# Setup-phase ordering of a two-stage pipelined gated attention and fp8 MLP kernel: Pool constants, separator helper, staging-buffer waits

A Trainium2 kernel in raw Bass, reviewed for correctness before it was run.

## The reference

~~~python
import numpy as np
import jax
import jax.numpy as jnp
def _softmax(x, axis=-1):
    return jax.nn.softmax(x, axis=axis)
def _gelu(x):
    return jax.nn.gelu(x, approximate=True)
def _silu(x):
    return jax.nn.silu(x)
def _sigmoid(x):
    return jax.nn.sigmoid(x)
def _layernorm(x, axis=-1, eps=1e-05):
    m = jnp.mean(x, axis=axis, keepdims=True)
    v = jnp.var(x, axis=axis, keepdims=True)
    return (x - m) / jnp.sqrt(v + eps)
def _scatter_add(tgt, idx, src, axis=0):
    return tgt.at[idx].add(src)
def _segment_sum(src, seg, n):
    return jax.ops.segment_sum(src, seg, n)
kernel_name = 'mk_flamingo_gated_d1_seqx_r4_79ccb0'
def setup_inputs(seed: int=0):
    np.random.seed(seed)
    _w = jnp.asarray
    def _rec_inputs():
        import jax
        import jax.numpy as jnp
        _rk = jax.random.key(seed)
        x = 7.22e-05 + 1 * jax.random.normal(jax.random.fold_in(_rk, 1), (16, 256, 512), jnp.float32)
        _lenS = 256 - jax.random.randint(jax.random.fold_in(_rk, 7), (16,), 0, max(1, 256 // 4) + 1, jnp.int32)
        _lenS2 = 256 - jax.random.randint(jax.random.fold_in(_rk, 8), (16,), 0, max(1, 256 // 4) + 1, jnp.int32)
        _ctx_512P = jax.random.normal(jax.random.fold_in(_rk, 11), (16, 16, 128), jnp.float32)
        _ctx_512c = jax.random.dirichlet(jax.random.fold_in(_rk, 511), 0.3 * jnp.ones((16,), jnp.float32), (16, 256))
        _ctx_512t = jnp.einsum('bsk,bkd->bsd', _ctx_512c, _ctx_512P)
        _ctx_512t = _ctx_512t * jax.lax.rsqrt(jnp.mean(jnp.square(_ctx_512t)) + 1e-12) * 0.953939
        ctx_512 = -0.000514642 + 1.00011 * (_ctx_512t + 0.3 * jax.random.normal(jax.random.fold_in(_rk, 611), (16, 256, 128), jnp.float32))
        _g = jax.random.normal(jax.random.fold_in(_rk, 9001), (2, 1), jnp.float32)
        _g = jnp.sign(_g) * jnp.maximum(jnp.abs(_g), 1.0) + (_g == 0) * 1.0
        g_xattn = _g[0]
        g_ffn = _g[1]
        return (x, ctx_512, g_xattn, g_ffn)
    x, ctx_512, g_xattn, g_ffn = _rec_inputs()
    def _L0_xattn_setup():
        import jax, jax.numpy as jnp
        import numpy as np
        B, S, H, NH, L = (2, 512, 512, 16, 128)
        HD = H // NH
        key = jax.random.key(seed)
        k1, k2, k3, k4, k5 = jax.random.split(key, 5)
        scale = 0.02
        return {'q': jax.random.normal(k1, (B, S, H), dtype=jnp.float32), 'latent_kv': jax.random.normal(k2, (B, S, L), dtype=jnp.float32), 'Wq': jax.random.normal(k3, (H, H), dtype=jnp.float32) * scale, 'Wkv_expand': jax.random.normal(k4, (2 * H, L), dtype=jnp.float32) * scale, 'Wout': jax.random.normal(k5, (H, H), dtype=jnp.float32) * scale}
    _L0_xattn_all = _L0_xattn_setup()
    _L0_xattn_in = {k: v for k, v in _L0_xattn_all.items() if k in ('Wq', 'Wkv_expand', 'Wout')}
    del _L0_xattn_all
    def _L0_ffn_setup():
        import jax, jax.numpy as jnp
        import numpy as np
        FP8_MAX = 448.0
        GLOBAL_DIV = 448.0 * 6.0
        def _fp8(x):
            return x.astype(jnp.float8_e4m3fn).astype(jnp.float32)
        def _reorder_quantize_x(x, idx):
            scale = jnp.max(jnp.abs(x)) / GLOBAL_DIV
            xr = (x / scale)[:, idx]
            scale_x = jnp.max(jnp.abs(xr), axis=1, keepdims=True) / FP8_MAX
            qx = _fp8(xr / scale_x)
            return (qx, scale_x, scale)
        def _qlinear(qx, scale_x, scale, W, idx, out_idx=None):
            Wr = W[:, idx]
            w_scale = jnp.max(jnp.abs(Wr), axis=1, keepdims=True) / FP8_MAX
            qw = _fp8(Wr / w_scale)
            y = qx * scale_x @ (qw * w_scale).T * scale
            if out_idx is not None:
                y = y[:, out_idx]
            return y
        key = jax.random.key(seed)
        ks = jax.random.split(key, 6)
        B, S, H, I = (2, 256, 512, 1408)
        return {'x': jax.random.normal(ks[0], (B, S, H), jnp.float32), 'w_gate': jax.random.normal(ks[1], (I, H), jnp.float32) * 0.02, 'w_up': jax.random.normal(ks[2], (I, H), jnp.float32) * 0.02, 'w_down': jax.random.normal(ks[3], (H, I), jnp.float32) * 0.02, 'up_reorder_index': jax.random.permutation(ks[4], jnp.arange(H, dtype=jnp.int64)), 'down_reorder_index': jax.random.permutation(ks[5], jnp.arange(I, dtype=jnp.int64))}
    _L0_ffn_all = _L0_ffn_setup()
    _L0_ffn_in = {k: v for k, v in _L0_ffn_all.items() if k in ('w_gate', 'w_up', 'w_down', 'up_reorder_index', 'down_reorder_index')}
    del _L0_ffn_all
    return {'x': x, 'ctx_512': ctx_512, 'g_xattn': g_xattn, 'g_ffn': g_ffn, 'L0_xattn_Wq': _L0_xattn_in['Wq'], 'L0_xattn_Wkv_expand': _L0_xattn_in['Wkv_expand'], 'L0_xattn_Wout': _L0_xattn_in['Wout'], 'L0_ffn_w_gate': _L0_ffn_in['w_gate'], 'L0_ffn_w_up': _L0_ffn_in['w_up'], 'L0_ffn_w_down': _L0_ffn_in['w_down'], 'L0_ffn_up_reorder_index': _L0_ffn_in['up_reorder_index'], 'L0_ffn_down_reorder_index': _L0_ffn_in['down_reorder_index']}
def reference(x, ctx_512, g_xattn, g_ffn, L0_xattn_Wq, L0_xattn_Wkv_expand, L0_xattn_Wout, L0_ffn_w_gate, L0_ffn_w_up, L0_ffn_w_down, L0_ffn_up_reorder_index, L0_ffn_down_reorder_index):
    import jax
    import jax.numpy as jnp
    def _L0_xattn_ref(q, latent_kv, Wq, Wkv_expand, Wout):
        import jax, jax.numpy as jnp
        import numpy as np
        B, S, H, NH, L = (2, 512, 512, 16, 128)
        HD = H // NH
        b, sq, _ = q.shape
        sk = latent_kv.shape[1]
        qp = q @ Wq.T
        kv = latent_kv @ Wkv_expand.T
        k, v = jnp.split(kv, 2, axis=-1)
        qh = qp.reshape(b, sq, NH, HD).transpose(0, 2, 1, 3)
        kh = k.reshape(b, sk, NH, HD).transpose(0, 2, 1, 3)
        vh = v.reshape(b, sk, NH, HD).transpose(0, 2, 1, 3)
        inv_sqrt_d = 1.0 / jnp.sqrt(jnp.float32(HD))
        scores = jnp.einsum('bhqd,bhkd->bhqk', qh, kh) * inv_sqrt_d
        causal = jnp.tril(jnp.ones((sq, sk), dtype=bool))
        scores = jnp.where(causal, scores, jnp.finfo(scores.dtype).min)
        attn = jax.nn.softmax(scores, axis=-1)
        out = jnp.einsum('bhqk,bhkd->bhqd', attn, vh)
        out = out.transpose(0, 2, 1, 3).reshape(b, sq, H)
        return out @ Wout.T
    def _L0_ffn_ref(x, w_gate, w_up, w_down, up_reorder_index, down_reorder_index):
        import jax, jax.numpy as jnp
        import numpy as np
        FP8_MAX = 448.0
        GLOBAL_DIV = 448.0 * 6.0
        def _fp8(x):
            return x.astype(jnp.float8_e4m3fn).astype(jnp.float32)
        def _reorder_quantize_x(x, idx):
            scale = jnp.max(jnp.abs(x)) / GLOBAL_DIV
            xr = (x / scale)[:, idx]
            scale_x = jnp.max(jnp.abs(xr), axis=1, keepdims=True) / FP8_MAX
            qx = _fp8(xr / scale_x)
            return (qx, scale_x, scale)
        def _qlinear(qx, scale_x, scale, W, idx, out_idx=None):
            Wr = W[:, idx]
            w_scale = jnp.max(jnp.abs(Wr), axis=1, keepdims=True) / FP8_MAX
            qw = _fp8(Wr / w_scale)
            y = qx * scale_x @ (qw * w_scale).T * scale
            if out_idx is not None:
                y = y[:, out_idx]
            return y
        B, S, H = x.shape
        xf = x.reshape(B * S, H)
        qx, sx, sc = _reorder_quantize_x(xf, up_reorder_index)
        g = _qlinear(qx, sx, sc, w_gate, up_reorder_index, out_idx=down_reorder_index)
        u = _qlinear(qx, sx, sc, w_up, up_reorder_index, out_idx=down_reorder_index)
        t = jax.nn.silu(g) * u
        qt, st, sct = _reorder_quantize_x(t, down_reorder_index)
        y = _qlinear(qt, st, sct, w_down, down_reorder_index)
        return y.reshape(B, S, H)
    x = x + jnp.tanh(g_xattn[0]) * _L0_xattn_ref(_layernorm(x, axis=-1), ctx_512, L0_xattn_Wq, L0_xattn_Wkv_expand, L0_xattn_Wout)
    x = x + jnp.tanh(g_ffn[0]) * _L0_ffn_ref(_layernorm(x, axis=-1), L0_ffn_w_gate, L0_ffn_w_up, L0_ffn_w_down, L0_ffn_up_reorder_index, L0_ffn_down_reorder_index)
    return x
_drawn_inputs = setup_inputs
def setup_inputs(seed=0):
    import zlib
    import numpy as np
    out = dict(_drawn_inputs(seed))
    spreads = {}
    factors = {'L0_xattn_Wq': 31.636}
    for name, (base, spread) in spreads.items():
        noise = np.random.default_rng([zlib.crc32(name.encode()), seed]).standard_normal(out[name].shape)
        drawn = base * np.exp(spread * noise) if base else spread * noise
        out[name] = jnp.asarray(drawn.astype(out[name].dtype))
    for name, factor in factors.items():
        out[name] = (out[name] * factor).astype(out[name].dtype)
    return out
~~~

## The kernel before

This version failed with a data race:

~~~text
RaceCondition: Serialization hazard (Pool instruction with Q7 core 6 writing SBUF partitions 96-111 then Pool instruction with Q7 core 0 writing SBUF partitions 96-111): the earlier instruction is Pool instruction #10 and engine Pool is only synchronized with Pool instructions through #4 when the current instruction issues; two Q7 cores both reading, or both writing, the same 16 SBUF partitions at the same time can corrupt data and hang the Pool engine (seen on trn2 hardware). Make the Pool engine wait for the earlier instruction's completion before it issues the current one.
Earlier instruction:
I-304 :  PL Memset out=[dt.float32@minus_half_set:[[2, 128], [1, 2]]] mode=Const constant=3204448256  update:S[s_const]++1
Current instruction:
I-305 :  PL Memset out=[dt.bfloat16@Q4_set+393216:[[4096, 32], [1, 4096]]] mode=Const constant=0  update:S[s_const]++1
~~~

Parts that the change does not touch are left out, as marked.

~~~python
from contextlib import ExitStack
import concourse.bass as bass
from concourse import mybir
P = 128
FP8_MAX = 448.0
ROUND_FLOOR = 1.5 * 2.0**-6
ROUND_LIFT = 2.0**20
LN_EPS = 1e-5
MASKED = -3.3e38
F32 = mybir.dt.float32
BF16 = mybir.dt.bfloat16
U32 = mybir.dt.uint32
ALU = mybir.AluOpType
ACT = mybir.ActivationFunctionType
AX = mybir.AxisListType
class Progress:
    def __init__(self, sem, steps):
        self.sem = sem
        self.steps = list(steps)
        self.at = 0
    def done(self, instruction, step):
        assert self.steps[self.at % len(self.steps)] == step, (step, self.steps[self.at % len(self.steps)])
        self.at += 1
        instruction.then_inc(self.sem, 1)
    def wait(self, eng, step, b):
        value = b * len(self.steps) + self.steps.index(step) + 1
        if isinstance(value, int) and value <= 0:
            return
        eng.wait_ge(self.sem, value)
class Loads:
    def __init__(self, sem, n):
        self.sem = sem
        self.n = n
    def started(self, dma):
        dma.then_inc(self.sem, 16)
    def wait(self, eng, b):
        value = (b + 1) * (16 * self.n)
        if isinstance(value, int) and value <= 0:
            return
        eng.wait_ge(self.sem, value)
def names(prefix, n):
    return [f"{prefix}{i}" for i in range(n)]
def gated_block_kernel(nc, x, ctx_in, g_x, g_f, w_q, w_kv, w_out, w_gate, w_up, w_down, down_index, out):
    NB, S, H = x.shape
    L = ctx_in.shape[2]
    I = w_gate.shape[0]
    HD = 32
    NH = H // HD
    TT = S // P
    KT = H // P
    IT = I // P
    G = P // HD
    NC = NH // 2
    SCALE = float(HD) ** -0.5
    assert (TT, L, KT * P, IT * P) == (2, P, H, I) and KT == 4 and G == 4
    with ExitStack() as stack:
        def sb(name, shape, dt=F32):
            return stack.enter_context(nc.sbuf_tensor(name, shape, dt))
        def sem(name):
            return stack.enter_context(nc.semaphore(name))
        att = [stack.enter_context(nc.psum_tensor(f"att{i}", [P, 1024], F32)) for i in range(2)]
        wk = [stack.enter_context(nc.psum_tensor(f"wk{i}", [P, 512], F32)) for i in range(2)]
        ff = [stack.enter_context(nc.psum_tensor(f"ff{i}", [P, 512], F32)) for i in range(2)]
# ... lines 64 to 86 left out
        cin = sb("cin", [P, TT, L])
        xres = sb("xres", [P, TT, H])
        bn = sb("bn", [P, TT, 6])
        mv = sb("mv", [P, TT, 2])
        var_eps = sb("var_eps", [P, TT])
        rstd = sb("rstd", [P, TT])
        xn = sb("xn", [P, TT, H])
        xTh = sb("xTh", [P, KT, S], BF16)
        xTl = sb("xTl", [P, KT, S], BF16)
        cTh = sb("cTh", [P, S], BF16)
        cTl = sb("cTl", [P, S], BF16)
        kh = sb("kh", [P, KT, S], BF16)
        kl = sb("kl", [P, KT, S], BF16)
        qh = sb("qh", [P, KT, S], BF16)
        ql = sb("ql", [P, KT, S], BF16)
        V = sb("V", [P, TT, H])
        Q4 = sb("Q4", [P, NH, S], BF16)
        K4 = sb("K4", [P, NH, S], BF16)
        mx = sb("mx", [P, TT, NH])
        m_parts = sb("m_parts", [P, 3, TT * NH], BF16)
        m_rest = sb("m_rest", [P, 2, TT * NH])
        mT = sb("mT", [3 * TT * NH, P], BF16)
        PT = sb("PT", [P, NC, 768])
        O = sb("O", [P, KT, S])
        rsum = sb("rsum", [P, S])
        R = sb("R", [P, KT, S])
        oh = sb("oh", [P, KT, S], BF16)
        ol = sb("ol", [P, KT, S], BF16)
        x1 = sb("x1", [P, TT, H])
        bn2 = sb("bn2", [P, TT, 6])
        mv2 = sb("mv2", [P, TT, 2])
        var_eps2 = sb("var_eps2", [P, TT])
        rstd2 = sb("rstd2", [P, TT])
        amax = sb("amax", [P, TT])
        ainv = sb("ainv", [P, TT])
        sx = sb("sx", [P, TT])
        T = sb("T", [P, IT, S])
        dq = sb("dq", [P, 2, IT, S], BF16)
        tmax = sb("tmax", [P, 2, S])
        tm = sb("tm", [P, TT])
        tinv = sb("tinv", [P, TT])
        st = sb("st", [P, TT])
        ob = sb("ob", [P, TT, H])
        raw_a = sb("raw_a", [P, IT * H])
        carved = [0]
        def carve(a, n, dt=F32):
            words = a * n * (2 if dt == BF16 else 4) // 4
            at, carved[0] = carved[0], carved[0] + words
            part = raw_a[:, at:at + words]
            part = part.bitcast(dt) if dt == BF16 else part
            return part.rearrange("p (a n) -> p a n", a=a)
        cx = carve(TT, H)
        dx = carve(TT, H, BF16)
        qx = carve(TT, H, BF16)
        qxT = carve(KT, S, BF16)
        gs = carve(2, S)
        sl = carve(2, S)
        yb = carve(TT, H)
        spread = carve(TT, P)
        spread2 = carve(TT, P)
        sxb = raw_a[:, carved[0]:carved[0] + S]
        tinvb = raw_a[:, carved[0] + S:carved[0] + 2 * S]
        assert carved[0] + 2 * S <= IT * H
        raw_q = PT[:, :, :].rearrange("p c n -> p (c n)")[:, 0:KT * H].rearrange("p (m h) -> p m h", m=KT)
        raw_kv = xn[:, :, :].rearrange("p t h -> p (t h)").rearrange("p (m l) -> p m l", l=L)
        raw_o = raw_a[:, 0:KT * H].rearrange("p (m h) -> p m h", m=KT)
        raw_gate = raw_a[:, :]
        raw_up = PT[:, :, :].rearrange("p c n -> p (c n)")[:, 0:IT * H]
        raw_down = raw_a[:, :]
        wd = T[:, :, :].bitcast(BF16).rearrange("p i s -> p (i s)")
        wq8 = dq[:, :, :, :].rearrange("p a i s -> p (a i s)")
        s_const = sem("s_const")
        s_index = sem("s_index")
        s_gates = sem("s_gates")
        s_raw = [sem(f"s_raw_{n}") for n in ("q", "kv", "o", "gate", "up", "down")]
        peW = Progress(sem("peW"), ["g"] + names("a", 10))
        actW = Progress(sem("actW"), ["tanh"] + names("a", 10))
        dveW = Progress(sem("dveW"), names("a", 10))
        w_steps = [s + str(j) for j in range(3) for s in ("mx", "rc", "iv", "sc", "x", "d", "y", "q")]
        dveF = Progress(sem("dveF"), w_steps + ["spread", "dsc"])
        peF = Progress(sem("peF"), names("t", 18) + ["sc"])
        actF = Progress(sem("actF"), ["abs0", "abs1"] + names("t", 6) + ["abs2"] + [f"t{n}" for n in range(6, 18)])
        load_x = Loads(sem("load_x"), 2)
        load_res = Loads(sem("load_res"), 1)
        stack_k = Loads(sem("stack_k"), 12)
        stack_q = Loads(sem("stack_q"), 13)
        stack_m = Loads(sem("stack_m"), 6)
        store = Loads(sem("store"), 1)
        proj = ["xT0", "xT1", "cT", "k0", "k1", "v0", "v1", "q0", "q1"]
        peA = Progress(sem("peA"), proj + names("S", NC) + ["mT", "ST0", "ST1", "ST2", "PV0", "ST3", "ST4", "PV1",
                                                            "ST5", "ST6", "PV2", "ST7", "PV3", "sum", "wo0", "wo1"])
        peB = Progress(sem("peB"), ["qxT", "sxb"] + names("gu", IT) + ["amT", "invb", "dn0", "dn1"])
        dveP = Progress(sem("dveP"), ["st0", "st1", "ag0", "ag1", "xn0", "xn1"])
        dveA = Progress(sem("dveA"), ["xT0", "xT1", "cT", "k0", "k1", "q0", "q1"]
                        + [f"mx{c}{h}" for c in range(NC) for h in "ab"]
                        + ["m1", "r1", "m2", "m3", "rc"] + names("sh", KT) + ["on", "ol", "x1_0", "x1_1"])
        dveB = Progress(sem("dveB"), ["st0", "st1", "ag0", "ag1", "c0", "c1", "am", "sx0", "sx1", "rc", "iv", "x0", "x1",
                                      "d", "y", "q", "sp0", "sp1"]
                        + mlp_steps(IT) + ["mt", "st_a", "st_b", "rc2", "iv2", "sq0", "sq1", "X", "D", "Y", "Q", "y0", "y1"])
        actA = Progress(sem("actA"), proj + ["mT", "e0", "e1", "e2", "O0", "e3", "e4", "O1", "e5", "e6", "O2", "e7", "O3", "oh"])
        actB = Progress(sem("actB"), ["absx", "qxT", "sxb"] + names("silu", IT) + ["invb", "absT"])
        poolP = Progress(sem("poolP"), ["ve", "rs"])
        poolA = Progress(sem("poolA"), [f"sel{c}{h}" for c in range(NC) for h in "ab"])
        poolB = Progress(sem("poolB"), ["ve", "rs", "o0", "o1"])
        wk_uses = proj + ["mT", "PV0", "PV1", "PV2", "PV3", "sum", "wo0", "wo1"]
        wk_freed = {n: (dveA, n) for n in proj if n[0] != "v"}
        wk_freed |= {"v0": (actA, "v0"), "v1": (actA, "v1"), "mT": (actA, "mT"), "sum": (dveA, "rc")}
        wk_freed |= {f"PV{g}": (actA, f"O{g}") for g in range(KT)} | {f"wo{t}": (dveA, f"x1_{t}") for t in range(TT)}
        ff_uses = ["qxT", "sxb"] + names("gu", IT) + ["amT", "invb", "dn0", "dn1"]
        ff_freed = {"qxT": (actB, "qxT"), "sxb": (actB, "sxb"), "amT": (dveB, "mt"), "invb": (actB, "invb"),
                    "dn0": (dveB, "y0"), "dn1": (dveB, "y1")} | {f"gu{n}": (dveB, f"t{n}") for n in range(IT)}
        def bank(banks, uses, freed, use, eng=None, b=None):
            n = uses.index(use)
            if eng is not None:
                before = uses[n - 2]
                before, lag = (uses[n - 2], 0) if n >= 2 else (uses[len(uses) - 1 - n], 1)
                progress, step = freed[before]
                progress.wait(eng, step, b - lag)
            return banks[n % 2]
        assert len(wk_uses) % 2 == 1 and len(ff_uses) % 2 == 1
        def wkb(use, eng=None, b=None):
            return bank(wk, wk_uses, wk_freed, use, eng, b)
        def ffb(use, eng=None, b=None):
            return bank(ff, ff_uses, ff_freed, use, eng, b)
        N_CONST = 9 + 3 + KT
        def apart(eng):
            eng.wait_ge(s_const, N_CONST)
        block = stack.enter_context(nc.Block())
        def pipeline(eng, iteration):
            iteration(1, 0, None)
            iteration(2, 1, 0)
            with eng.Fori(2, NB - 1) as i:
                iteration(i + 1, i, i - 1)
            iteration(None, NB - 1, NB - 2)
            iteration(None, None, NB - 1)
        @block.sync
        def _(sp):
            def load(b):
                dveP.wait(sp, "xn1", b - 1)
                load_x.started(sp.dma_start(xin[:, :, :], x[b].rearrange("(t p) h -> p t h", p=P)))
                peA.wait(sp, "cT", b - 1)
                load_x.started(sp.dma_start(cin[:, :, :], ctx_in[b].rearrange("(t p) l -> p t l", p=P)))
            sp.dma_start(gates[0:1, 0:1], g_x.rearrange("(a n) -> a n", a=1)).then_inc(s_gates, 16)
            sp.dma_start(gates[0:1, 1:2], g_f.rearrange("(a n) -> a n", a=1)).then_inc(s_gates, 16)
            sp.dma_start(raw_kv, w_kv.rearrange("(m p) l -> p m l", p=P)).then_inc(s_raw[1], 16)
            sp.dma_start(raw_q, w_q.rearrange("(m p) h -> p m h", p=P)).then_inc(s_raw[0], 16)
            sp.dma_start(raw_o, w_out.rearrange("(m p) h -> p m h", p=P)).then_inc(s_raw[2], 16)
            load(0)
            def iteration(p, a, b):
                if a is not None:
                    Q5 = Q4[:, :, :].rearrange("p (g j) s -> p g j s", j=G)
                    K5 = K4[:, :, :].rearrange("p (g j) s -> p g j s", j=G)
                    peA.wait(sp, "ST7", a - 1)
                    actA.wait(sp, "k1", a)
                    dveA.wait(sp, "k1", a)
                    for r, part in enumerate((kh, kh, kl)):
                        for j in range(G):
                            stack_k.started(sp.dma_start(K5[HD * r:HD * r + HD, :, j, :], part[HD * j:HD * j + HD, :, :]))
                    stack_q.started(sp.dma_start(Q4[96:99, :, :], K4[99:102, :, :]))
                    actA.wait(sp, "q1", a)
                    dveA.wait(sp, "q1", a)
                    for r, part in enumerate((qh, ql, qh)):
                        for j in range(G):
                            stack_q.started(sp.dma_start(Q5[HD * r:HD * r + HD, :, j, :], part[HD * j:HD * j + HD, :, :]))
                    dveA.wait(sp, "x1_1", a - 1)
                    load_res.started(sp.dma_start(xres[:, :, :], x[a].rearrange("(t p) h -> p t h", p=P)))
                if p is not None:
                    load(p)
                if a is not None:
                    actA.wait(sp, "mT", a)
                    for r in range(3):
                        for t in range(TT):
                            rows = mT[(r * TT + t) * NH:(r * TT + t + 1) * NH, :]
                            stack_m.started(sp.dma_start(Q4[96 + r:97 + r, :, t * P:(t + 1) * P], rows))
                if b is not None:
                    poolB.wait(sp, "o1", b)
                    store.started(sp.dma_start(out[b].rearrange("(t p) h -> p t h", p=P), ob[:, :, :]))
            iteration(1, 0, None)
            dveF.wait(sp, "y0", 0)
            sp.dma_start(raw_down.rearrange("p (m i) -> p m i", m=KT), w_down.rearrange("(m p) i -> p m i", p=P))\
                .then_inc(s_raw[5], 16)
            iteration(2, 1, 0)
            with sp.Fori(2, NB - 1) as i:
                iteration(i + 1, i, i - 1)
            iteration(None, NB - 1, NB - 2)
            iteration(None, None, NB - 1)
            store.wait(sp, NB - 1)
        @block.gpsimd
        def _(pool):
            n_const = [0]
            def const(instruction, wait=False):
                instruction.then_inc(s_const, 1)
                n_const[0] += 1
                if wait:
                    pool.wait_ge(s_const, n_const[0])
            const(pool.memset(ident[:, :], 0.0))
            const(pool.memset(identb[:, :], 0.0))
            const(pool.memset(causal4[:, :, :], 0.0))
            const(pool.memset(ones[:, :], 1.0))
            const(pool.memset(pick[:, :, :], 0.0))
            const(pool.memset(minus_half[:, :], -0.5))
            const(pool.memset(Q4[96:128, :, :], 0.0))
            const(pool.memset(K4[96:128, :, :], 0.0), wait=True)
            const(pool.memset(K4[96:99, :, :], 1.0))
            for m in (ident, identb):
                const(pool.affine_select(out=m[:, :], in_=m[:, :], compare_op=ALU.not_equal, fill=1.0,
                                         base=0, pattern=[[-1, P]], channel_multiplier=1))
            const(pool.affine_select(out=causal4[:, :, :], in_=causal4[:, :, :], compare_op=ALU.is_ge, fill=MASKED,
                                     base=0, pattern=[[0, 4], [-1, P]], channel_multiplier=1))
            for g in range(KT):
                const(pool.memset(pick[:, g, :].rearrange("p (a b) -> p a b", b=4)[:, :, g:g + 1], 1.0))
            pool.dma_start(index[:, :], down_index.rearrange("(i p) -> p i", p=P), allow_slow_non_contiguous=True)\
                .then_inc(s_index, 16)
            pool.wait_ge(s_index, 16)
            peW.wait(pool, "a9", 0)
            for i in range(IT):
                pool.indirect_dma_start(
                    out=raw_gate[:, i * H:(i + 1) * H], out_offset=None, in_=w_gate[:, :],
                    in_offset=bass.IndirectOffsetOnAxis(ap=index[:, i:i + 1], axis=0)).then_inc(s_raw[3], 16)
            def iteration(p, a, b):
                if b is not None:
                    dveB.wait(pool, "ag1", b)
                    apart(pool)
                    poolB.done(pool.tensor_scalar(var_eps2[:, :], mv2[:, :, 1], LN_EPS, None, ALU.add), "ve")
                    poolB.wait(pool, "ve", b)
                    poolB.done(pool.tensor_tensor(rstd2[:, :], var_eps2[:, :], minus_half[:, :], ALU.pow), "rs")
                if a is not None:
                    for c in range(NC):
                        actA.wait(pool, f"e{c}", a)
                        apart(pool)
                        for h, view in (("a", PT[:, c, 0:512].rearrange("p (h s) -> p h s", s=S)[:, :, 0:P]),
                                        ("b", PT[:, c, 512:768].rearrange("p (h s) -> p h s", s=P))):
                            poolA.done(pool.affine_select(out=view, in_=view, compare_op=ALU.is_ge, fill=0.0, base=0,
                                                          pattern=[[0, 2], [1, P]], channel_multiplier=-1), f"sel{c}{h}")
                if p is not None:
                    pool_ln(p)
                if b is not None:
                    store.wait(pool, b - 1)
                    for t in range(TT):
                        dveB.wait(pool, f"y{t}", b)
                        poolB.done(pool.tensor_tensor(ob[:, t, :], yb[:, t, :], x1[:, t, :], ALU.add), f"o{t}")
            def pool_ln(p):
                dveP.wait(pool, "ag1", p)
                apart(pool)
                poolP.done(pool.tensor_scalar(var_eps[:, :], mv[:, :, 1], LN_EPS, None, ALU.add), "ve")
                poolP.wait(pool, "ve", p)
                poolP.done(pool.tensor_tensor(rstd[:, :], var_eps[:, :], minus_half[:, :], ALU.pow), "rs")
            pool_ln(0)
            iteration(1, 0, None)
            peA.wait(pool, "sum", 0)
            for i in range(IT):
                pool.indirect_dma_start(
                    out=raw_up[:, i * H:(i + 1) * H], out_offset=None, in_=w_up[:, :],
                    in_offset=bass.IndirectOffsetOnAxis(ap=index[:, i:i + 1], axis=0)).then_inc(s_raw[4], 16)
            iteration(2, 1, 0)
            with pool.Fori(2, NB - 1) as i:
                iteration(i + 1, i, i - 1)
            iteration(None, NB - 1, NB - 2)
            iteration(None, None, NB - 1)
        ring = [wk[0], wk[1], ff[0], ff[1]]
        w_parts = [(WkvTh[:, 512 * j:512 * j + 512], WkvTl[:, 512 * j:512 * j + 512]) for j in range(2)]
        w_parts += [(WqTh[:, k, :], WqTl[:, k, :]) for k in range(KT)]
        w_parts += [(WoTh[:, k, :], WoTl[:, k, :]) for k in range(KT)]
        def mlp_weights():
            for j in range(3):
                for i in range(0, IT, 2):
                    yield j, i, min(2, IT - i)
        @block.tensor
        def _(pe):
            pe.wait_ge(s_const, N_CONST)
            pe.wait_ge(s_gates, 32)
            peW.done(pe.matmul(att[0][:, 0:2], ones[0:1, :], gates[0:1, :], start=True, stop=True), "g")
            for n in range(10):
                if n in (0, 2, 6):
                    pe.wait_ge(s_raw[{0: 1, 2: 0, 6: 2}[n]], 16)
                if n >= 4:
# ... lines 363 to 409 left out
            def scores(b, c):
# ... lines 411 to 418 left out
                pe.matmul(w[:, 0:512], identb[:, :], causal4[:, :, :].rearrange("p a k -> p (a k)"),
                          start=True, stop=False, skip_group_check=True)
                for h in range(2):
                    q0, q1 = Q4[:, 2 * c + h, 0:P], Q4[:, 2 * c + h, P:S]
                    k0, k1 = K4[:, 2 * c + h, 0:P], K4[:, 2 * c + h, P:S]
                    pe.matmul(w[:, h * P:(h + 1) * P], q0, k0, start=False, stop=True, skip_group_check=True)
                    pe.matmul(w[:, (2 + h) * P:(3 + h) * P], q1, k1, start=False, stop=True, skip_group_check=True)
                    last = pe.matmul(w[:, (4 + h) * P:(5 + h) * P], q1, k0, start=True, stop=True)
                peA.done(last, f"S{c}")
            def shifted(b, c):
# ... lines 429 to 435 left out
                for h in range(2):
                    head = 2 * c + h
                    pe.matmul(w[:, h * S:(h + 1) * S], K4[:, head, 0:P], Q4[:, head, :], start=True, stop=True)
                    last = pe.matmul(w[:, (4 + h) * P:(5 + h) * P], K4[:, head, P:S], Q4[:, head, P:S], start=True, stop=True)
                peA.done(last, f"ST{c}")
            def weighted(b, g):
# ... lines 442 to 445 left out
                for t in range(TT):
                    for j in range(G):
                        c, h = 2 * g + j // 2, j % 2
                        p = PT[:, c, h * S:(h + 1) * S] if t == 0 else PT[:, c, (4 + h) * P:(5 + h) * P]
                        last = pe.matmul(w[HD * j:HD * j + HD, t * P:S], V[:, t, (G * g + j) * HD:(G * g + j + 1) * HD], p,
                                         start=(t == 0), stop=(t == TT - 1), skip_group_check=True)
                peA.done(last, f"PV{g}")
            def sums(b):
                w = wkb("sum", pe, b)
                for g in range(KT):
                    for t in range(TT):
                        for j in range(G):
                            c, h = 2 * g + j // 2, j % 2
                            p = PT[:, c, h * S:(h + 1) * S] if t == 0 else PT[:, c, (4 + h) * P:(5 + h) * P]
                            last = pe.matmul(w[HD * j:HD * j + HD, t * P:S], pick[:, g, :], p, start=(g == 0 and t == 0),
                                             stop=(g == KT - 1 and t == TT - 1), skip_group_check=True)
                peA.done(last, "sum")
            def projected(b, t):
# ... lines 464 to 470 left out
            def mlp_in(b):
# ... lines 472 to 479 left out
                for t in range(TT):
                    last = pe.matmul(w[:, t * P:(t + 1) * P], spread[:, t, :], ident[:, :], start=True, stop=True)
                peB.done(last, "sxb")
            def gate_up(b, n):
# ... lines 484 to 497 left out
            def row_inv(b):
                dveB.wait(pe, "sq1", b)
                w = ffb("invb", pe, b)
                for t in range(TT):
                    last = pe.matmul(w[:, t * P:(t + 1) * P], spread2[:, t, :], ident[:, :], start=True, stop=True)
                peB.done(last, "invb")
            def down(b, t):
# ... lines 505 to 541 left out
            for n, (j, i, k) in enumerate(mlp_weights()):
                if i == 0:
                    dveF.wait(pe, f"q{j}", 0)
                if n >= 2:
                    actF.wait(pe, f"t{n - 2}", 0)
# ... lines 547 to 556 left out
                peF.done(last, f"t{n}")
            dveF.wait(pe, "spread", 0)
            actF.wait(pe, "t16", 0)
            for m in range(KT):
                last = pe.matmul(ff[0][:, m * P:(m + 1) * P], cx[:, 0, m * P:(m + 1) * P], ident[:, :], start=True, stop=True)
            peF.done(last, "sc")
            dveF.wait(pe, "dsc", 0)
            iteration(2, 1, 0)
            with pe.Fori(2, NB - 1) as i:
# ... lines 566 to 569 left out
        def _(act):
# ... lines 571 to 641 left out
            raws = (raw_gate, raw_up, raw_down)
            lift(actF, dveF, "x0", raws[0], wd, "abs0", 0)
            dveF.wait(act, "q0", 0)
            lift(actF, dveF, "x1", raws[1], wd, "abs1", 0)
            for n, (j, i, k) in enumerate(mlp_weights()):
                if n == 6:
                    dveF.wait(act, "q1", 0)
                    lift(actF, dveF, "x2", raws[2], wd, "abs2", 0)
                peF.wait(act, f"t{n}", 0)
                w = ff[n % 2][:, :].bitcast(BF16)
# ... lines 652 to 663 left out
        def _(dve):
# ... lines 665 to 676 left out
            def mlp_matrix(j, raw, rows):
                n = (IT * H) // rows
                dve.wait_ge(s_raw[3 + j], 16 * (1 if j == 2 else IT))
                r = raw.rearrange("p (n f) -> p n f", n=n)
                dveF.done(dve.tensor_reduce(wmax[:, j, 0:n], r, AX.X, ALU.max, apply_absolute_value=True), f"mx{j}")
                dveF.wait(dve, f"mx{j}", 0)
                dveF.done(dve.reciprocal(winv[:, j, 0:n], wmax[:, j, 0:n]), f"rc{j}")
                dveF.wait(dve, f"rc{j}", 0)
                dveF.done(dve.tensor_scalar(winv[:, j, 0:n], winv[:, j, 0:n], FP8_MAX, None, ALU.mult), f"iv{j}")
                dveF.done(dve.tensor_scalar(wscale[:, j, 0:n], wmax[:, j, 0:n], 1.0 / FP8_MAX, None, ALU.mult), f"sc{j}")
                dveF.wait(dve, f"iv{j}", 0)
                for m in range(n):
                    last = dve.tensor_scalar(r[:, m, :], r[:, m, :], winv[:, j, m:m + 1], None, ALU.mult)
                dveF.done(last, f"x{j}")
                if j:
                    peF.wait(dve, f"t{6 * j - 1}", 0)
                to_fp8(dveF, 0, raw, wd, wq8, [f"x{j}", f"d{j}", f"y{j}", f"q{j}"],
                       lambda eng, b: actF.wait(eng, f"abs{j}", b))
            def layer_norm(b):
                load_x.wait(dve, b)
                for t in range(TT):
                    dveP.done(dve.bn_stats(bn[:, t, :], xin[:, t, :]), f"st{t}")
                for t in range(TT):
                    dveP.wait(dve, f"st{t}", b)
                    apart(dve)
                    dveP.done(dve.bn_aggr(mv[:, t, :], bn[:, t, :]), f"ag{t}")
                peA.wait(dve, "xT1", b - 1)
# ... lines 704 to 733 left out
            def normalise(b):
                peA.wait(dve, "sum", b)
                dveA.done(dve.reciprocal(rsum[:, :], wkb("sum")[:, 0:S]), "rc")
                dveA.wait(dve, "rc", b)
                apart(dve)
                for g in range(KT):
                    dveA.done(dve.stream_shuffle(out=R[:, g, :], in_=rsum[:, :], mask=[g] * HD), f"sh{g}")
# ... lines 741 to 752 left out
            def norm2_stats(b):
# ... lines 754 to 756 left out
                for t in range(TT):
                    dveB.wait(dve, f"st{t}", b)
                    apart(dve)
                    dveB.done(dve.bn_aggr(mv2[:, t, :], bn2[:, t, :]), f"ag{t}")
                for t in range(TT):
                    dveB.wait(dve, f"ag{t}", b)
                    dveB.done(dve.tensor_scalar(cx[:, t, :], x1[:, t, :], mv2[:, t, 0:1], None, ALU.subtract), f"c{t}")
            def norm2_scales(b):
                dveB.wait(dve, "c1", b)
                dveB.done(dve.tensor_reduce(amax[:, :], cx[:, :, :], AX.X, ALU.max, apply_absolute_value=True), "am")
                poolB.wait(dve, "rs", b)
                dveB.wait(dve, "am", b)
# ... lines 769 to 777 left out
            def norm2_fp8(b):
                peB.wait(dve, "qxT", b - 1)
                to_fp8(dveB, b, cx[:, :, :], dx[:, :, :], qx[:, :, :], ["x1", "d", "y", "q"],
                       lambda eng, b: actB.wait(eng, "absx", b))
                peB.wait(dve, "sxb", b - 1)
                for t in range(TT):
                    dveB.done(dve.tensor_scalar(spread[:, t, :], ones[:, :], sx[:, t:t + 1], None, ALU.mult), f"sp{t}")
            def gate(b, n):
                if n == 0:
# ... lines 787 to 798 left out
            def largest(b, n):
# ... lines 800 to 803 left out
                dveB.done(dve.tensor_reduce(tmax[:, n, :], T[:, first:last, :].rearrange("p i s -> p s i"), AX.X, ALU.max,
                                            apply_absolute_value=True), f"ac{n}")
            def mlp_scales(b):
                peB.wait(dve, "amT", b)
                dveB.done(dve.tensor_reduce(tm[:, :], ffb("amT")[:, :].rearrange("p (t i) -> p t i", t=TT), AX.X, ALU.max), "mt")
                dveB.wait(dve, "mt", b)
                dveB.done(dve.tensor_tensor(st[:, :], tm[:, :], sx[:, :], ALU.mult), "st_a")
                dveB.wait(dve, "st_a", b)
                dveB.done(dve.tensor_scalar(st[:, :], st[:, :], 1.0 / FP8_MAX, None, ALU.mult), "st_b")
                dveB.done(dve.reciprocal(tinv[:, :], tm[:, :]), "rc2")
                dveB.wait(dve, "rc2", b)
                dveB.done(dve.tensor_scalar(tinv[:, :], tinv[:, :], FP8_MAX, None, ALU.mult), "iv2")
                dveB.wait(dve, "iv2", b)
                peB.wait(dve, "invb", b - 1)
                for t in range(TT):
                    dveB.done(dve.tensor_scalar(spread2[:, t, :], ones[:, :], tinv[:, t:t + 1], None, ALU.mult), f"sq{t}")
            def mlp_fp8(b):
                actB.wait(dve, "invb", b)
                dveB.wait(dve, "ac1", b)
                dveB.done(dve.tensor_tensor(T[:, :, :], T[:, :, :], tinvb[:, :].unsqueeze(1).to_broadcast([P, IT, S]),
                                            ALU.mult), "X")
                flat = lambda ap: ap.rearrange("p i s -> p (i s)")
                to_fp8(dveB, b, flat(T[:, :, :]), flat(dq[:, 0, :, :]), flat(dq[:, 1, :, :]), ["X", "D", "Y", "Q"],
                       lambda eng, b: actB.wait(eng, "absT", b))
            def mlp_out(b, t):
                peB.wait(dve, f"dn{t}", b)
                poolB.wait(dve, f"o{t}", b - 1)
                dveB.done(dve.scalar_tensor_tensor(out=yb[:, t, :], in0=ffb(f"dn{t}")[:, :], scalar=st[:, t:t + 1],
                                                   in1=down_scale[:, :], op0=ALU.mult, op1=ALU.mult), f"y{t}")
            def iteration(p, a, b):
                if a is not None:
                    peA.wait(dve, "q1", a - 1)
                    take2(a, "xT0", xTl, xTh)
                    take2(a, "xT1", xTl, xTh)
                if b is not None:
                    norm2_stats(b)
                if a is not None:
                    take_low(a, "cT", wkb("cT")[:, 0:S], cTl[:, :], cTh[:, :])
                    stack_k.wait(dve, a - 1)
                    take2(a, "k0", kl, kh)
                    take2(a, "k1", kl, kh)
                if b is not None:
                    norm2_scales(b)
                if a is not None:
                    stack_q.wait(dve, a - 1)
                    take2(a, "q0", ql, qh)
                    take2(a, "q1", ql, qh)
                if b is not None:
                    norm2_fp8(b)
                for n in range(IT + 2):
                    if b is not None:
                        for step, m in mlp_order(IT, n):
                            {"gs": gate, "t": up, "ac": largest}[step](b, m)
                    if a is not None and 3 <= n < 3 + NC:
                        maxima(a, n - 3)
                if a is not None:
                    max_parts(a)
                if b is not None:
                    mlp_scales(b)
                    mlp_fp8(b)
                if a is not None:
                    normalise(a)
                if p is not None:
                    layer_norm(p)
                if b is not None:
                    mlp_out(b, 0)
                    mlp_out(b, 1)
                if a is not None:
                    residual(a)
            dve.wait_ge(s_const, N_CONST)
            layer_norm(0)
            iteration(1, 0, None)
            mlp_matrix(0, raw_gate, H)
            mlp_matrix(1, raw_up, H)
            mlp_matrix(2, raw_down, I)
            dveF.wait(dve, "sc2", 0)
            for m in range(KT):
                last = dve.tensor_scalar(cx[:, 0, m * P:(m + 1) * P], ones[:, :], wscale[:, 2, m:m + 1], None, ALU.mult)
            dveF.done(last, "spread")
            peF.wait(dve, "sc", 0)
            actW.wait(dve, "tanh", 0)
            dveF.done(dve.tensor_scalar(down_scale[:, :], ff[0][:, :], tanh_g[:, 1:2], None, ALU.mult), "dsc")
            dveF.wait(dve, "dsc", 0)
            iteration(2, 1, 0)
            with dve.Fori(2, NB - 1) as i:
                iteration(i + 1, i, i - 1)
            iteration(None, NB - 1, NB - 2)
            iteration(None, None, NB - 1)
def mlp_order(n_tiles, n):
    halves = {7: 0, n_tiles + 1: 1}
    return ([(s, m) for s, m in (("gs", n), ("t", n - 1)) if 0 <= m < n_tiles]
            + ([("ac", halves[n])] if n in halves else []))
def mlp_steps(n_tiles):
    return [f"{s}{m}" for n in range(n_tiles + 2) for s, m in mlp_order(n_tiles, n)]
_INS = ["x", "ctx_512", "g_xattn", "g_ffn", "L0_xattn_Wq", "L0_xattn_Wkv_expand", "L0_xattn_Wout",
        "L0_ffn_w_gate", "L0_ffn_w_up", "L0_ffn_w_down", "L0_ffn_down_reorder_index"]
def kernel(**inputs):
    import numpy as _np
    import concourse.bacc as _bacc
    from concourse import mybir as _mybir
    from concourse.bass_utils import run_bass_kernel_spmd as _run
    nc = _bacc.Bacc("TRN2", target_bir_lowering=False, num_devices=1)
    arrays, args = {}, []
    for name in _INS:
        a = _np.ascontiguousarray(inputs[name])
        arrays[f"in_{name}_dram"] = a
        args.append(nc.dram_tensor(f"in_{name}_dram", a.shape, _mybir.dt.from_np(a.dtype), kind="ExternalInput").ap())
    args.append(nc.dram_tensor("out_0_dram", inputs["x"].shape, F32, kind="ExternalOutput").ap())
    gated_block_kernel(nc, *args)
    r = _run(nc, [arrays], core_ids=[0])
    return r.results[0]["out_0_dram"]
~~~

## The change

The change makes every constant-building Pool instruction complete before the next one issues, so that no two Q7 cores work on the same SBUF partitions at once. The `apart` helper, which stands between a loop-valued wait and the next instruction, becomes an increment of a dedicated semaphore `s_apart`, and SP gains one such separator. Two setup waits move to the last fp8 step of a weight matrix (`q0`, `q2`), so that `raw_a` is reloaded or recarved only once the quantiser has finished with it.

~~~diff
--- before.py
+++ after.py
@@ -156,8 +156,9 @@
         wd = T[:, :, :].bitcast(BF16).rearrange("p i s -> p (i s)")
         wq8 = dq[:, :, :, :].rearrange("p a i s -> p (a i s)")
         s_const = sem("s_const")
         s_index = sem("s_index")
+        s_apart = sem("s_apart")
         s_gates = sem("s_gates")
         s_raw = [sem(f"s_raw_{n}") for n in ("q", "kv", "o", "gate", "up", "down")]
         peW = Progress(sem("peW"), ["g"] + names("a", 10))
         actW = Progress(sem("actW"), ["tanh"] + names("a", 10))
@@ -209,9 +210,9 @@
         def ffb(use, eng=None, b=None):
             return bank(ff, ff_uses, ff_freed, use, eng, b)
         N_CONST = 9 + 3 + KT
         def apart(eng):
-            eng.wait_ge(s_const, N_CONST)
+            eng.sem_inc(s_apart, 1)
         block = stack.enter_context(nc.Block())
         def pipeline(eng, iteration):
             iteration(1, 0, None)
             iteration(2, 1, 0)
@@ -243,8 +244,9 @@
                         for j in range(G):
                             stack_k.started(sp.dma_start(K5[HD * r:HD * r + HD, :, j, :], part[HD * j:HD * j + HD, :, :]))
                     stack_q.started(sp.dma_start(Q4[96:99, :, :], K4[99:102, :, :]))
                     actA.wait(sp, "q1", a)
+                    apart(sp)
                     dveA.wait(sp, "q1", a)
                     for r, part in enumerate((qh, ql, qh)):
                         for j in range(G):
                             stack_q.started(sp.dma_start(Q5[HD * r:HD * r + HD, :, j, :], part[HD * j:HD * j + HD, :, :]))
@@ -261,9 +263,9 @@
                 if b is not None:
                     poolB.wait(sp, "o1", b)
                     store.started(sp.dma_start(out[b].rearrange("(t p) h -> p t h", p=P), ob[:, :, :]))
             iteration(1, 0, None)
-            dveF.wait(sp, "y0", 0)
+            dveF.wait(sp, "q0", 0)
             sp.dma_start(raw_down.rearrange("p (m i) -> p m i", m=KT), w_down.rearrange("(m p) i -> p m i", p=P))\
                 .then_inc(s_raw[5], 16)
             iteration(2, 1, 0)
             with sp.Fori(2, NB - 1) as i:
@@ -273,21 +275,20 @@
             store.wait(sp, NB - 1)
         @block.gpsimd
         def _(pool):
             n_const = [0]
-            def const(instruction, wait=False):
+            def const(instruction):
                 instruction.then_inc(s_const, 1)
                 n_const[0] += 1
-                if wait:
-                    pool.wait_ge(s_const, n_const[0])
+                pool.wait_ge(s_const, n_const[0])
             const(pool.memset(ident[:, :], 0.0))
             const(pool.memset(identb[:, :], 0.0))
             const(pool.memset(causal4[:, :, :], 0.0))
             const(pool.memset(ones[:, :], 1.0))
             const(pool.memset(pick[:, :, :], 0.0))
             const(pool.memset(minus_half[:, :], -0.5))
             const(pool.memset(Q4[96:128, :, :], 0.0))
-            const(pool.memset(K4[96:128, :, :], 0.0), wait=True)
+            const(pool.memset(K4[96:128, :, :], 0.0))
             const(pool.memset(K4[96:99, :, :], 1.0))
             for m in (ident, identb):
                 const(pool.affine_select(out=m[:, :], in_=m[:, :], compare_op=ALU.not_equal, fill=1.0,
                                          base=0, pattern=[[-1, P]], channel_multiplier=1))
@@ -875,9 +876,9 @@
             iteration(1, 0, None)
             mlp_matrix(0, raw_gate, H)
             mlp_matrix(1, raw_up, H)
             mlp_matrix(2, raw_down, I)
-            dveF.wait(dve, "sc2", 0)
+            dveF.wait(dve, "q2", 0)
             for m in range(KT):
                 last = dve.tensor_scalar(cx[:, 0, m * P:(m + 1) * P], ones[:, :], wscale[:, 2, m:m + 1], None, ALU.mult)
             dveF.done(last, "spread")
             peF.wait(dve, "sc", 0)
~~~

## The check

The check is the build for the chip, then a run in the instruction-level simulator with its race detector on. The run must end, and the outputs must be finite and agree with the reference within bounds. The ways it can end:

A. it passes
B. a data race: two accesses to the same memory (SBUF, PSUM or DRAM) that nothing orders, a PSUM bank conflict among them
C. a semaphore race: a wait that different increments can meet, or an increment or clear that is not ordered with a wait and can change what the wait sees
D. deadlock or hang: instructions wait on each other for ever, whether the build finds the cycle, the simulator stops, or the run times out
E. NaN or inf turns up in an output or on the way
F. wrong values: finite, but they differ from the reference by more than the check allows
G. a read of memory that was never written or still holds another tile's data, or an access out of bounds
H. the build refuses the kernel: no space, an operand or instruction that the hardware rules do not allow, or a check of the builder such as low-precision accumulation
I. the chip stops the program with an error

## The review, before the run

**Pool constants.** The reported hazard was a full-height memset (core 6 on partitions 96-111) followed by `Q4[96:128]`, where core 0 serves partition 96. `const` now always ends in `pool.wait_ge(s_const, n_const[0])`, so each of these instructions completes before the next issues. The Trainium skill's GPSIMD page says consecutive Pool instructions are no barrier between cores and asks for exactly such a wait. The count is 9 memsets, 2+1 affine selects and 4 `pick` memsets. That makes 16, equal to `N_CONST = 9 + 3 + KT`. Only Pool increments `s_const`, so no wait is ambiguous.

**Later Pool compute.** All of it covers 128 partitions, so core k stays on its own 16. The step from `var_eps` to `rstd` is covered by `poolP.wait(pool, "ve", p)`, and the batch-b pair likewise. The indirect gathers of `w_up` follow an unwaited `pow` from `pool_ln(1)`. They would matter only if the detector assigns index reads to particular Q7 cores. The diff leaves this unchanged.

**What the old `apart` ordered.** It was also a real wait for all constants.
- Pool reads `minus_half` only after its own waited constants.
- DVE still runs `dve.wait_ge(s_const, N_CONST)`, and PE does the same at its start.
- SP's copy `Q4[96:99] <- K4[99:102]` follows `actA.wait(sp, "k1", a)`, and that ACT step consumes PE work that follows the constants.

No constant loses its order.

**`s_apart`.** SP, Pool and DVE increment it and no visible line waits on it, so no threshold can be met by the wrong increment. Pool adds about 10 per batch, DVE at least 5 and SP 1. Over 16 batches that is a few hundred. A register-valued wait before `sem_inc` still blocks the in-order sequencer, so `bn_aggr`, `stream_shuffle` and `affine_select` keep their dependencies.

**`raw_a` reload.** `raw_gate`, `raw_down` and the carved tiles share `raw_a`. The steps are mx, rc, iv, sc, x, d, y, q, so `y0` is count 7 and `q0` is count 8. Waiting for `q0` covers any last read of `raw` by the quantiser. ACT's `abs0` precedes that through the callback. No cycle appears: DVE reaches `q0` before it needs `s_raw[5]`, and SP has already issued batch 0's stacks, `load(1)` and `load_res`.

**`cx` after `raw_down`.** `dveF.wait(dve, "q2", 0)` is count 24 and sits just before `spread` in the step list. It implies `sc2`, so `wscale` is ready. It also covers the reads of `raw_down` before `cx` overwrites columns 0-511. `peF.wait(dve, "sc", 0)` later protects `cx` from reuse.

**Other weight staging.** ACT waits `q0` and `q1` before overwriting `wd`. DVE waits `t5` and `t11` before overwriting `wq8`. ACT lifts `x2` at n=6, and DVE signals `x2` before it waits `t11`, so neither side blocks the other.

**Loop counts.** Batches 0 and 1 are peeled, `Fori` covers a=2..14, and 15 is the tail. `stack_k` has 12 DMAs, `stack_q` 1+12 and `stack_m` 6, matching `Loads`. Next-batch stacks wait for `ST7` of the previous batch.

**PSUM.** The tensors use 4+2+2 = 8 banks. Both use lists have odd length, so the two lag cases in `bank` select the right earlier user. `weighted` and `sums` start each column quadrant separately. That agrees with the PSUM page of the Trainium skill, where `first_mm` clears one bank across the written quadrants only.

**Bounds and numerics.** The carve ends at 5120 + 512 = 5632 = `IT * H`. `pick` fills rows 0-3 modulo 4, so the reciprocal never sees an unwritten row or a zero sum. Lift by 2^20 gives fp32 spacing 2^(e-3), which is E4M3's, and the floor handles subnormals. `MASKED` fits bf16.

**Least trust.** The least certain place is the `apart` helper itself: a bare increment from several engines, paired with waits whose build lowering is not visible. Next is the unseen ACT, PE and DVE code, since the old run stopped before reaching it.

Chances: A 0.60, B 0.17, C 0.06, D 0.04, E 0.01, F 0.04, G 0.02, H 0.05, I 0.01.

Forecast: A

## The result

The version passed the check.

## Why

The earlier run decides the first point. It stopped between the `minus_half` memset, which the report calls Pool instruction #10, and `Q4[96:128, :, :]`, with Pool "only synchronized with Pool instructions through #4". `minus_half` is the sixth constant in code order, so if the Pool numbers run on without a gap `ident` is #5 and no constant had been waited for. The report gives partitions 96-111 to core 6 in the full-height memset and to core 0 in the memset that starts at partition 96. Cores therefore count from an instruction's start partition there.

`const` now ends every call with `pool.wait_ge(s_const, n_const[0])`, where `n_const` already includes that instruction. A single wait at the reported pair would have been too small a repair. `K4[96:99, :, :]` was followed, without a wait, by a full-height `affine_select` on `ident`, which again gives partitions 96-111 to two cores. The new rule covers both pairs. There are 16 calls, equal to `N_CONST`, so PE and DVE can still meet their starting waits.

`apart` formerly waited for all constants as well as standing between instructions. In the lines shown, dropping that wait is safe because the order is held elsewhere. Pool waited for its own 16 before `pool_ln(0)` reads `minus_half`, and DVE has `dve.wait_ge(s_const, N_CONST)` before `layer_norm(0)`. SP copies `K4[99:102, :, :]` only after `actA.wait(sp, "k1", a)`, which, by the step names (ACT's body is left out), stands behind PE's opening wait. Had any engine relied on `apart` alone, the constants would have been read unordered. No line shown waits on `s_apart`, so the increments shown, from three engines, meet no threshold there.

The wait before `raw_down` is loaded moved from `y0`, count 7, to `q0`, count 8. `raw_down` and `raw_gate` are the same `raw_a`, so the load must follow the quantiser's last use of it. The later wait adds no cycle: DVE reaches `q0` with its batch-0 iteration, whose SP transfers are issued earlier, the `w_gate` gathers and ACT's `abs0`, none of which needs this SP load.

Before `spread`, the wait moved from `sc2`, count 20, to `q2`, count 24. The target `cx[:, 0, ...]` is columns 0-511 of `raw_a`, under `raw_down`. Program order on DVE alone is not completion; count 24 covers every quantiser step.

The evidence does not settle which of the other edits were needed. The earlier run stopped in the constants, and no run isolates the `y0` to `q0` move, the `sc2` to `q2` move or the new `apart`. The body of `to_fp8` is left out, so whether `q` still reads `raw_a` is not shown. Nor does anything shown say why a bare increment had to replace the wait in `apart`, or whether the old form would have failed.

## On a chip

No chip run is shown. The ScalarE page of the Trainium skill gives measured `exp` errors of up to 165 ULP from its table evaluation, and nothing shown says the simulator reproduces them, so values close to an fp8 rounding step could fall differently on a chip.

## The review in hindsight

The forecast was right. The deciding step was to ask "What the old `apart` ordered" and to find, for the engines whose lines are shown, another line that holds the constants' order. Counting 16 constant calls against `N_CONST` closed the repair itself, and the counts 7 against 8 and 24 before `spread` closed the two moved waits.

One real flaw is small. The sentence "Lift by 2^20 gives fp32 spacing 2^(e-3), which is E4M3's, and the floor handles subnormals" is stated as settled, although only `ROUND_LIFT` and `ROUND_FLOOR` are visible and the bodies of `lift` and `to_fp8` are left out. The arithmetic holds for an addition of that form; that the code performs it was inferred and should have been marked so. The review also did not name the second cross-core pair, `K4[96:99]` followed by the `ident` select, which shows that a wait at the reported pair alone would not have been enough.

## What to carry to other kernels

When a race report names one pair of Pool instructions, list every pair, neighbouring or not, that has no completion wait between its two instructions and whose start partitions differ, because the report stops at the first; an instruction that starts at partition 96 can put a different Q7 core on the same partitions. When a helper that waits is replaced by one that does not, list what the old wait ordered and find another line for each engine. When a staging buffer has several names over one allocation, make the wait before its reuse cover the last step of every previous user, on each engine that touches it, since program order on one engine does not imply completion.
